# A change to a kernel

A Trainium2 kernel in raw Bass. Each change is traced through the code before it is run; then its result is given, and at the end why.

## The inputs

The reference program's inputs, by name, type and shape:

~~~text
x: float32 [64, 64, 512]
itok_B_0_6: int32 [64]
itok_B_1_198: int32 [64]
cond_1: float32 [64, 1]
itok_B_0_7: int32 [64]
L0_cond_W: float32 [512, 512]
L0_cond_A: float32 [8, 16, 512]
L0_cond_Bm: float32 [8, 512, 16]
L0_cond_scalings: float32 [8]
L1_cond_weights: float32 [200, 64, 64]
L2_cond_Wq: float32 [512, 512]
L2_cond_Wk: float32 [512, 512]
L2_cond_Wv: float32 [512, 512]
L2_cond_Wo: float32 [512, 512]
L3_cond_weights: float32 [8, 64, 64]
~~~

## The kernel

This version passes the check below. Parts that the changes do not touch are left out, as marked.

~~~python
import math
from contextlib import ExitStack
import concourse.bass as bass
from concourse import mybir
F32 = mybir.dt.float32
F32R = mybir.dt.float32r
I32 = mybir.dt.int32
ALU = mybir.AluOpType
ACT = mybir.ActivationFunctionType
AX = mybir.AxisListType
P = 128
SEQS, S, D = 64, 64, 512
NC = D // P
TILES = 2
PT = TILES * P
PAIRS = SEQS * S // PT
PSEQ = PT // S
SEQT = P // S
HEADS, HD = 16, 32
JG = P // HD
HG = 2
ADAPTERS, RANK = 8, 16
MASKED = -1.0e30
BETA_MAX = 4.0
BANK = 512
# ... lines 26 to 40 stand in the diff
        def sem(name):
            return ctx.enter_context(nc.semaphore(name))
# ... lines 43 to 49 stand in the diff
        scal_rows = sb("scal_rows", [P, 1])
        own_rows = sb("own_rows", [PSEQ * RANK, PSEQ])
        own_half = sb("own_half", [PSEQ * RANK, SEQT])
# ... lines 53 to 65 left out
        w_hi = sb("w_hi", [P, NW, NC, D], F32R)
        w_lo = sb("w_lo", [P, NW, NC, D], F32R)
# ... lines 68 to 74 left out
        a_sel = sb("a_sel", [P, NC, PSEQ * RANK])
        b_sel = sb("b_sel", [3 * SEQT * RANK, TILES, D], F32R)
        xa_low = sb("xa_low", [PSEQ * RANK, P])
        xa_sum = sb("xa_sum", [PSEQ * RANK, P])
        xa = sb("xa", [PSEQ * RANK, P])
# ... lines 80 to 88 stand in the diff
        qT = qkT[:, 0]
        kT = qkT[:, 1]
        v = sb("v", [P, TILES, D])
        probs = sb("probs", [P, HG, HEADS * S])
        row_max = sb("row_max", [P, HG, HEADS])
        row_sum = sb("row_sum", [P, HG, HEADS])
        row_inv = sb("row_inv", [P, HG, HEADS])
        probsT = sb("probsT", [P, HG, HEADS * S])
        attnT_hi = sb("attnT_hi", [P, NC, PT], F32R)
        attnT_lo = sb("attnT_lo", [P, NC, PT], F32R)
# ... lines 99 to 103 left out
        w3_in = sb("w3_in", [P, TILES, S])
# ... lines 105 to 121 left out
        bank = [banks[:, b * BANK:(b + 1) * BANK] for b in range(8)]
# ... lines 123 to 144 left out
        w3_loaded = sem("w3_loaded")
# ... lines 146 to 163 left out
        av_mm = sem("av_mm")
# ... lines 165 to 172 left out
        xa_summed = sem("xa_summed")
        xa_scaled = sem("xa_scaled")
        xa_hi_done = sem("xa_hi_done")
        xa_hi_placed = sem("xa_hi_placed")
        xa_lo_placed = sem("xa_lo_placed")
        x0_copied_act = sem("x0_copied_act")
# ... lines 179 to 185 stand in the diff
        k_copied_dve = sem("k_copied_dve")
        q_scaled = sem("q_scaled")
        v_copied = sem("v_copied")
# ... lines 189 to 191 left out
        exp_done = sem("exp_done")
        sum_done = sem("sum_done")
        inv_done = sem("inv_done")
# ... lines 195 to 202 stand in the diff
        y_copied_dve = sem("y_copied_dve")
        w1_ready = sem("w1_ready")
        w3_ready = sem("w3_ready")
        GROUP_A, GROUP_B = 4, 5
        GROUPS_OF = {W0: range(0, 4), WK: range(6, 10), WQ: range(10, 14), WV: range(14, 18), WO: range(18, 22)}
# ... lines 208 to 218 left out
        def key_columns(m, t, r):
            at = (m // 2 * TILES + t) * P + r * S
            return slice(at, at + S)
        def own_tokens(t, r):
            return slice(t * P + r * S, t * P + (r + 1) * S)
# ... lines 224 to 230 stand in the diff
            return ap.rearrange("q (p c) -> q c p", c=NC)
        def in_chunks(ap):
            return ap.rearrange("p (c n) -> p c n", n=P)
        def after(i, n):
            return not isinstance(i, int) or 0 <= i + n < PAIRS
        def out_banks(i):
            return OUT if after(i, 1) else MIX
        def last_attn(ap, t, r):
            return ap.rearrange("p m (t b s) -> p m t b s", t=TILES, b=SEQT)[:, :, t, r]
        def last_attn_bank(t, r):
            return bank[SC[TILES * t + r]][:, 0:PT].rearrange("p (m s) -> p m s", m=NC)
# ... lines 242 to 244 left out
        def in_steps(engine, step):
# ... lines 246 to 248 left out
            for i in range(LAST_ALIKE + 1, PAIRS):
                step(i)
        @block.sync
        def _(sp):
            sp.sem_inc(y_stored, 1)
# ... lines 254 to 261 stand in the diff
            def gather_b(at):
                for n in range(PSEQ):
                    t, b = divmod(n, SEQT)
                    for k, part in enumerate((0, 0, 1)):
                        row = (k * SEQT + b) * RANK
                        sp.dma_start(b_sel[row:row + RANK, t, :].bitcast(F32),
                                     b_parts[part, bass.ds(at[n] * RANK, RANK), :]).then_inc(b_loaded, 16)
            def load_x(i):
                for g in range(JG):
# ... lines 271 to 276 stand in the diff
                sp.dma_start(out_v[i] if isinstance(i, int)
                             else out_v[bass.ds(i, 1)].rearrange("a p t d -> (a p) t d"), y).then_inc(y_stored, 16)
            sp.dma_start(idx0_row[:], idx0.rearrange("(a n) -> a n", a=1)).then_inc(idx0_loaded, 16)
            sp.dma_start(scal_row[:], scal.rearrange("(a n) -> a n", a=1)).then_inc(scal_loaded, 16)
            sp.dma_start(cond_row[:], cond.rearrange("n a -> a n")).then_inc(cond_loaded, 16)
            sp.dma_start(a_nat, A.rearrange("n r d -> (n r) d")).then_inc(a_loaded, 16)
            sp.dma_start(idx1_row[:], idx1.rearrange("(a n) -> a n", a=1)).then_inc(w1_loaded, 16)
            sp.dma_start(idx3_row[:], idx3.rearrange("(a n) -> a n", a=1)).then_inc(w3_loaded, 16)
            sp.wait_ge(w1_loaded, 16)
            gather(w1_in, w1, pair_indices(idx1_row, w1.shape[0], 0), w1_loaded, False)
            sp.wait_ge(idx0_loaded, 16)
            adapters_of_pair1 = pair_indices(idx0_row, ADAPTERS, 1)
            load_x(1)
            sp.wait_ge(turned_lo, GROUP_B + 1)
            for part, b_part in enumerate((b_hi, b_lo)):
                sp.dma_start(b_parts[part], b_part[:].bitcast(F32)).then_inc(b_parts_stored, 16)
            sp.wait_ge(w3_loaded, 16)
            gather(w3_in, w3, pair_indices(idx3_row, w3.shape[0], 0), w3_loaded, True)
            sp.wait_ge(b_parts_stored, 16 * 2)
            gather_b(adapters_of_pair1)
            def gather_w1(i):
                at = pair_indices(idx1_row, w1.shape[0], i)
                sp.wait_ge(w1_ready, i)
                gather(w1_in, w1, at, w1_loaded, False)
            def turned_in(i):
                sp.wait_ge(x_turned, i - 1)
                load_x(i)
            def gather_own_b(i):
                at = pair_indices(idx0_row, ADAPTERS, i)
                sp.wait_ge(x0_mm, TILES * i)
# ... lines 307 to 326 stand in the diff
                if t == 1:
                    sp.wait_ge(y_copied_dve, PAIRS)
                sp.dma_start(out_v[PAIRS - 1][:, t, :], y[:, t, :]).then_inc(y_stored, 16)
            sp.wait_ge(y_stored, 1 + 16 * (PAIRS + 1))
        @block.tensor
        def _(pe):
# ... lines 333 to 347 left out
            def turn_part(k, dc):
                if dc == 0:
                    if k == W0:
                        pe.wait_ge(diag_added, 1)
                    else:
                        pe.wait_ge(w_loaded[k], 16)
                turn(GROUPS_OF[k][dc], pieces_of(k, dc))
# ... lines 355 to 361 left out
            def spread_rows():
# ... lines 363 to 365 left out
                at = 0
# ... lines 367 to 378 left out
            def first_adapters_up():
                pe.wait_ge(turned_lo, GROUP_B + 1)
                pe.wait_ge(xa_first_split, 1)
                for t in range(TILES):
                    for xa_part, b_part in ((xa_first_hi, b_hi), (xa_first_hi, b_lo), (xa_first_lo, b_hi)):
# ... lines 384 to 395 stand in the diff
                last.then_inc(xa_mm, 1)
            def layer0_part(t, c):
                nc.tensor.matmul(bank[MIX[t]][:], xT_hi[:, c, tok(t)], w_hi[:, W0, c, :],
                                 start=(c == 0), stop=False)
                nc.tensor.matmul(bank[MIX[t]][:], xT_hi[:, c, tok(t)], w_lo[:, W0, c, :],
# ... lines 401 to 403 left out
            def layer0(i):
                pe.wait_ge(xT_split, i)
                for t in range(TILES):
                    for c in range(NC):
                        layer0_part(t, c)
                    adapters_up(i, t)
            def adapters_up(i, t):
                if t == 0:
                    pe.wait_ge(b_loaded, 16 * 3 * PSEQ * i)
# ... lines 413 to 421 left out
            def layer1_ready(i):
                pe.wait_ge(w1_ready, i + 1)
                pe.wait_ge(x0_copied_act, i + 1)
                pe.wait_ge(x0_copied_dve, i + 1)
            def layer1():
                mix(x0, w1_own, MIX, x1_mm)
            def turn_x1(i, t, pieces):
                for c in pieces:
                    last = nc.tensor.transpose(bank[X1T[t]][:, c * P:(c + 1) * P],
                                               x1[:, t, c * P:(c + 1) * P], ident[:])
                if pieces[-1] == NC - 1:
                    last.then_inc(x1T_mm, 1)
# ... lines 434 to 445 left out
            def key_part(i, m):
                last = project_T(WK, MIX, m, split=TILES * (i + 1) if m == 0 else None)
                if m % 2 == 1:
                    last.then_inc(k_mm, 1)
            def query_part(m):
                last = project_T(WQ, Q, m)
# ... lines 452 to 462 stand in the diff
                        nc.tensor.matmul(bank[OUT[t]][:], x1T_hi[:, c, tok(t)], w_lo[:, WV, c, :],
                                         start=False, stop=False)
                        last = nc.tensor.matmul(bank[OUT[t]][:], x1T_lo[:, c, tok(t)], w_hi[:, WV, c, :],
                                                start=False, stop=(c == NC - 1))
                    last.then_inc(v_mm, 1)
            def scores(i):
                for mm, k_copied in enumerate((k_copied_act, k_copied_dve)):
                    pe.wait_ge(k_copied, i + 1)
                    pe.wait_ge(q_scaled, 2 * i + mm + 1)
                    for t in range(TILES):
                        for r in range(SEQT):
                            for h in range(2):
                                for j in range(JG):
                                    m, rows = 2 * mm + h, slice(j * HD, (j + 1) * HD)
# ... lines 477 to 480 left out
            def turn_probs(i, g, pieces):
                for at in pieces:
                    n, c = divmod(at, NC)
                    last = nc.tensor.transpose(bank[SC[2 * g + n]][:, c * P:(c + 1) * P],
                                               probs[:, g, at * P:(at + 1) * P], ident[:])
                    if at % NC == NC - 1:
                        last.then_inc(pT_mm, 1)
            def pT_copied(i, groups):
                pe.wait_ge(pT_copied_act, HG * i + groups)
                pe.wait_ge(pT_copied_dve, HG * i + groups)
            def attend():
                for t in range(TILES):
                    for m in range(NC):
                        for r in range(SEQT):
                            for j in range(JG):
                                at = j % 2 * BANK + (m // 2 * TILES + t) * P + m % 2 * S
                                head = (JG * m + j) * HD
                                last = nc.tensor.matmul(
                                    attn_bank(r)[j * HD:(j + 1) * HD, m, t, :], v[half(r), t, head:head + HD],
                                    probsT[half(r), j // 2, at:at + S], start=True, stop=True)
                last.then_inc(av_mm, 1)
            def attend_last():
                for t in range(TILES):
                    for m in range(NC):
                        for r in range(SEQT):
                            for j in range(JG):
                                at = j % 2 * BANK + (m // 2 * TILES + t) * P + m % 2 * S
                                head = (JG * m + j) * HD
                                last = nc.tensor.matmul(
                                    last_attn_bank(t, r)[j * HD:(j + 1) * HD, m, :], v[half(r), t, head:head + HD],
                                    probsT[half(r), j // 2, at:at + S], start=True, stop=True)
                    last.then_inc(av_mm, 1)
# ... lines 513 to 521 stand in the diff
                    nc.tensor.matmul(at[:], attnT_hi[:, c, tok(t)], w_lo[:, WO, c, :], start=False, stop=False)
                if not after(i, 1):
                    pe.wait_ge(attn_split, SEQT * (i + t + 1))
                elif t == 0:
                    pe.wait_ge(attn_split, SEQT * (i + 1))
# ... lines 527 to 530 left out
            def layer3_ready(i):
                pe.wait_ge(w3_ready, i + 1)
                pe.wait_ge(x2_added, TILES * (i + 1))
            def layer3(i):
                mix(x2, w3_own, out_banks(i), y_mm)
# ... lines 536 to 597 stand in the diff
            spread_rows()
            for c in range(NC):
                if c == NC - 1:
                    pe.wait_ge(first_copied, TILES)
                turn_part(W0, c)
# ... lines 603 to 606 left out
            for c in range(NC):
                pe.wait_ge(turned_lo, GROUPS_OF[W0][c] + 1)
# ... lines 609 to 625 left out
            pe.wait_ge(turned_lo, GROUPS_OF[WK][-1] + 1)
            turn_x1(0, 0, range(NC))
            pe.wait_ge(x1_copied_dve, 1)
# ... lines 629 to 631 left out
            pe.wait_ge(x1_hi_done, TILES)
            for m in range(NC):
                key_part(0, m)
                if m == 0:
                    pe.wait_ge(tables_done, PSEQ)
                else:
                    turn_part(WV, m)
            pe.wait_ge(turned_lo, GROUPS_OF[WQ][-1] + 1)
            for m in range(NC):
                if m == 2:
# ... lines 642 to 647 stand in the diff
            for t in range(TILES):
                layer2_out(PAIRS - 1, t)
            pe.wait_ge(w3_ready, PAIRS)
            pe.wait_ge(x2_added, TILES * (PAIRS - 1) + 1)
            for r in range(SEQT):
                nc.tensor.matmul(bank[MIX[0]][half(r), :], w3_own[half(r), 0, :], x2[half(r), 0, :],
                                 start=True, stop=True).then_inc(y_mm, 1)
            pe.wait_ge(x2_added, TILES * PAIRS)
            pe.wait_ge(y_copied_act, PAIRS - 1)
# ... lines 657 to 662 left out
        def _(act):
            def copy(dst, src):
                return nc.scalar.activation(dst, src, ACT.Copy)
# ... lines 666 to 671 left out
            def take_hi(g, dst, src=None):
                act.wait_ge(turned, g + 1)
                copy(dst, bank_of_group(g) if src is None else src).then_inc(turned_hi, 1)
            def x_hi(i):
                act.wait_ge(x_turned, i)
                if not (isinstance(i, int) and i == 1):
                    act.wait_ge(x0_mm, TILES * i)
                copy(xT_hi[:], xT[:]).then_inc(xT_hi_done, 1)
            def select_a(i):
                if not (isinstance(i, int) and i == 0):
                    act.wait_ge(xa_mm, i)
                for n in range(PSEQ):
                    at = act.value_load(idx0_row[0:1, bass.ds(i * PSEQ + n, 1)], min_val=0, max_val=ADAPTERS - 1)
                    last = copy(a_sel[:, :, n * RANK:(n + 1) * RANK], a_all[:, :, bass.ds(at * RANK, RANK)])
                last.then_inc(a_ready, 1)
            def xa_low_part(i):
                act.wait_ge(xa_mm, i + 1)
                copy(xa_low[:], bank[DOWN][half(1), 0:P]).then_inc(xa_low_done, 1)
            def xa_hi_part(i):
                act.wait_ge(xa_scaled, i)
                copy(xa_hi[:], xa[:]).then_inc(xa_hi_done, 1)
# ... lines 693 to 696 left out
                for t in range(TILES):
                    for part in (0, 2):
                        last = copy(xa_parts[part * n:(part + 1) * n, t, :], xa_hi[t * n:(t + 1) * n, :])
                last.then_inc(xa_hi_placed, 1)
            def x0_copy(i):
                act.wait_ge(x0_mm, TILES * i + 1)
# ... lines 703 to 709 stand in the diff
                for t in range(TILES):
                    act.wait_ge(x1T_mm, TILES * i + t + 1)
                    copy(x1T_hi[:, :, tok(t)], in_chunks(bank[X1T[t]])).then_inc(x1_hi_done, 1)
            def copy_k(i):
                act.wait_ge(k_mm, 2 * i + 1)
                copy(kT[:, 0:2, :], bank[MIX[0]].rearrange("p (m n) -> p m n", n=PT)).then_inc(k_copied_act, 1)
            def copy_v(i, t):
                act.wait_ge(v_mm, TILES * i + t + 1)
                copy(v[:, t, :], bank[OUT[t]]).then_inc(v_copied, 1)
            def exp(i, g):
                act.wait_ge(s_less_max, HG * i + g + 1)
                nc.scalar.activation(probs[:, g, :], probs[:, g, :], ACT.Exp).then_inc(exp_done, 1)
            def copy_pT(i, g):
                act.wait_ge(pT_mm, 2 * (HG * i + g) + 2)
                copy(probsT[:, g, BANK:2 * BANK], bank[SC[2 * g + 1]]).then_inc(pT_copied_act, 1)
            def copy_y(i):
                act.wait_ge(y_stored, 1 + 16 * i)
                act.wait_ge(y_mm, TILES * SEQT * i + SEQT)
                copy(y[:, 0, :], bank[out_banks(i)[0]]).then_inc(y_copied_act, 1)
            def step(i):
                prev, nxt, nxt2 = after(i, -1), after(i, 1), after(i, 2)
                if nxt2:
                    select_a(i + 2)
# ... lines 733 to 769 stand in the diff
            for t in range(TILES):
                act.wait_ge(xT_mm, t + 1)
                copy(xT_hi[:, :, tok(t)], in_chunks(bank[SC[t]])).then_inc(first_hi_done, 1)
            load_w(WK, Wk)
            for t in range(TILES):
                act.wait_ge(first_lo_done, t + 1)
                copy(xT[:, :, tok(t)], in_chunks(bank[SC[t]])).then_inc(first_copied, 1)
# ... lines 777 to 784 left out
            copy(xa_first_hi, xa_first).then_inc(xa_first_hi_done, 1)
# ... lines 786 to 815 left out
        def _(dve):
            def copy(dst, src):
                return nc.vector.tensor_copy(dst, src)
            def rest(dst, whole, hi):
                return nc.vector.tensor_tensor(dst, whole, hi.bitcast(F32), ALU.subtract)
            def take_lo(g, dst, hi, src=None):
                dve.wait_ge(turned_hi, g + 1)
                rest(dst, bank_of_group(g) if src is None else src, hi).then_inc(turned_lo, 1)
            def turn_x(i):
                dve.wait_ge(x_loaded, 16 * JG * i)
                dve.wait_ge(xa_mm, i)
                nc.vector.transpose(xT[:].rearrange("p c (b j) -> p b c j", j=SQ),
                                    x_in[:].rearrange("p b (e c) -> p b c e", c=NC)).then_inc(x_turned, 1)
            def x_lo(i):
                dve.wait_ge(xT_hi_done, i)
                rest(xT_lo[:], xT[:], xT_hi[:]).then_inc(xT_split, 1)
            def sum_xa(i):
                dve.wait_ge(xa_low_done, i)
                nc.vector.tensor_tensor(xa_sum[:], bank[DOWN][half(0), 0:P], xa_low[:], ALU.add)\
                    .then_inc(xa_summed, 1)
            def scale_xa(i):
                dve.wait_ge(xa_summed, i)
                nc.vector.tensor_tensor(
                    xa[:].rearrange("p (b s) -> p b s", s=S), xa_sum[:].rearrange("p (b s) -> p b s", s=S),
                    own_half[:].unsqueeze(2).to_broadcast([PSEQ * RANK, SEQT, S]), ALU.mult).then_inc(xa_scaled, 1)
            def xa_lo_part(i):
                dve.wait_ge(xa_hi_done, i)
                if not (isinstance(i, int) and i == 0):
                    dve.wait_ge(x0_mm, TILES * i)
                n = SEQT * RANK
                for t in range(TILES):
                    rows = slice(t * n, (t + 1) * n)
                    last = rest(xa_parts[n:2 * n, t, :], xa[rows, :], xa_hi[rows, :])
                last.then_inc(xa_lo_placed, 1)
            def x0_copy(i):
                dve.wait_ge(x0_mm, TILES * (i + 1))
# ... lines 852 to 858 stand in the diff
                for t in range(TILES):
                    dve.wait_ge(x1_hi_done, TILES * i + t + 1)
                    rest(x1T_lo[:, :, tok(t)], in_chunks(bank[X1T[t]]), x1T_hi[:, :, tok(t)]).then_inc(x1_split, 1)
            def copy_k(i):
                dve.wait_ge(k_mm, 2 * (i + 1))
                copy(kT[:, 2:4, :], bank[MIX[1]].rearrange("p (m n) -> p m n", n=PT)).then_inc(k_copied_dve, 1)
            def scale_q(i):
                for n in range(2):
                    dve.wait_ge(q_mm, 2 * i + n + 1)
                    nc.vector.tensor_tensor(
                        qT[:, 2 * n:2 * n + 2, :].rearrange("p m (q s) -> p m q s", s=S),
                        bank[Q[n]].rearrange("p (m q s) -> p m q s", m=2, s=S),
                        beta[:, bass.ds(i * PSEQ, PSEQ)].unsqueeze(1).unsqueeze(3)
                        .to_broadcast([P, 2, PSEQ, S]), ALU.mult).then_inc(q_scaled, 1)
            def mask_and_max(i, g):
# ... lines 874 to 879 left out
                dve.wait_ge(s_masked, HG * i + g + 1)
                nc.vector.tensor_reduce(row_max[:, g, :], heads(probs[:, g, :]), AX.X, ALU.max).then_inc(s_max, 1)
            def sums(i, g):
                dve.wait_ge(exp_done, HG * i + g + 1)
                nc.vector.tensor_reduce(row_sum[:, g, :], heads(probs[:, g, :]), AX.X, ALU.add).then_inc(sum_done, 1)
                dve.wait_ge(sum_done, HG * i + g + 1)
                nc.vector.reciprocal(row_inv[:, g, :], row_sum[:, g, :]).then_inc(inv_done, 1)
                if g == 1:
                    dve.wait_ge(inv_done, HG * i + g + 1)
                    nc.vector.tensor_tensor(heads(probs[:, g, :]), heads(probs[:, g, :]),
                                            row_inv[:, g, :].unsqueeze(2).to_broadcast([P, HEADS, S]),
                                            ALU.mult).then_inc(probs_done[g], 1)
            def copy_y(i):
                dve.wait_ge(y_stored, 1 + 16 * i)
# ... lines 894 to 900 stand in the diff
                dve.wait_ge(pT_mm, 2 * (HG * i + g) + 1)
                copy(probsT[:, g, 0:BANK], bank[SC[2 * g]]).then_inc(pT_copied_dve, 1)
            def step(i):
                prev, nxt, nxt2 = after(i, -1), after(i, 1), after(i, 2)
                for g in range(HG):
# ... lines 906 to 956 stand in the diff
            dve.wait_ge(idx0_loaded, 16)
            copy(idx0_first[:], idx0_row[:, 0:PSEQ]).then_inc(idx0_cast, 1)
            for t in range(TILES):
                dve.wait_ge(first_hi_done, t + 1)
                rest(xT_lo[:, :, tok(t)], in_chunks(bank[SC[t]]), xT_hi[:, :, tok(t)]).then_inc(first_lo_done, 1)
# ... lines 962 to 966 left out
            nc.vector.tensor_reduce(adapter_from[:], from_adapter[:], AX.X, ALU.add).then_inc(adapter_step, 1)
# ... lines 968 to 1023 left out
            copy(y[:, 1, 0:HALF_D], bank[MIX[1]][:, 0:HALF_D]).then_inc(y_copied_dve, 1)
        @block.gpsimd
        def _(pool):
# ... lines 1027 to 1029 left out
            def build_w1(i):
                if not (isinstance(i, int) and i == 0):
                    pool.wait_ge(x1_mm, TILES * SEQT * i)
                pool.wait_ge(w1_loaded, 16 * (1 + PSEQ) + 16 * PSEQ * i)
                add_identity(w1_own, w1_in).then_inc(w1_ready, 1)
            def build_w3(i):
                if not (isinstance(i, int) and i == 0):
                    pool.wait_ge(y_mm, TILES * SEQT * i)
                pool.wait_ge(w3_loaded, 16 * (1 + PSEQ) + 16 * PSEQ * i)
                add_identity(w3_own, w3_in).then_inc(w3_ready, 1)
# ... lines 1040 to 1064 stand in the diff
            nc.gpsimd.memset(own_rows[:], 1.0).then_inc(consts_step, 1)
            pool.wait_ge(ident_step, 1)
            nc.gpsimd.affine_select(out=ident[:], in_=ident[:], compare_op=ALU.not_equal, fill=1.0, base=0,
# ... lines 1068 to 1071 left out
            nc.gpsimd.affine_select(out=own_rows[:], in_=own_rows[:], compare_op=ALU.is_ge, fill=0.0, base=0,
                                    pattern=[[-RANK, PSEQ]], channel_multiplier=1).then_inc(consts_step, 1)
# ... lines 1074 to 1118 left out
~~~

## The check

Each version is built for the chip and then run in the instruction-level simulator with its race detector on. The run must end, and the outputs must be finite and agree with the reference within bounds. A version can fail by a data race, a semaphore race, a deadlock, NaN or inf, wrong values, a read of memory that it has not written, or a refusal by the build. The simulator fills memory that was never written with NaN and refuses most reads of bytes that still belong to an earlier tile. The race detector takes semaphore waits and drains, with what follows from them, as order. Queue order serves between TensorE's matmuls and transposes, except in the row-tile case below; on another engine it does not order a compute instruction's write after an earlier compute instruction's read, whatever the distance. It also counts as data races, when nothing orders them, two engines on one PSUM bank and 32-partition quadrant, reads included; two matmuls from different row tiles of one tiling mode into one bank and quadrant; and two Pool instructions in which different Q7 cores both read or both write the same 16 partitions, the cores being counted from each operand's start partition. A wait on an engine's compute instruction covers its earlier compute instructions. Most reads of SBUF or PSUM bytes last written under another tensor's name are refused, padding included.

## Change 1, to the kernel above

~~~diff
--- before.py
+++ after.py
@@ -26,15 +26,16 @@
 NW = 5
 W0, WQ, WK, WV, WO = range(NW)
 OUT, MIX, SC = (0, 1), (2, 3), (4, 5, 6, 7)
-X1T, Q = SC[0:2], (OUT[0], MIX[0])
+X1T, Q, AT = SC[0:2], (OUT[0], MIX[0]), (OUT[1], MIX[1])
 SQ = 32
 BLOCKS = PT // SQ
-DOWN = OUT[1]
+DOWN = MIX[1]
 def cond_resid_kernel(nc, x, idx0, idx1, cond, idx3, W, A, Bm, scal, w1, Wq, Wk, Wv, Wo, w3, out):
     x_v = x.rearrange("(i t b) s d -> i (b s) t d", t=TILES, b=SEQT)
     x_blocks = x.rearrange("(i q) (h j) (g n) -> i g j (q h) n", q=PSEQ, j=SQ, g=JG)
     out_v = out.rearrange("(i t b) s d -> i (b s) t d", t=TILES, b=SEQT)
     b_parts = nc.dram_tensor("b_parts", [2, ADAPTERS * RANK, D], F32, kind="Internal").ap()
+    x1_rows = nc.dram_tensor("x1_rows", [PAIRS, TILES, P, D], F32, kind="Internal").ap()
     with ExitStack() as ctx:
         def sb(name, shape, dt=F32):
             return ctx.enter_context(nc.sbuf_tensor(name, shape, dt))
@@ -43,7 +44,6 @@
         ctx.enter_context(nc.allow_non_contiguous_dma(reason="a few small tables are loaded once"))
         ident = sb("ident", [P, P])
         own = sb("own", [P, S])
-        zero = sb("zero", [P, TILES])
         mask = sb("mask", [P, S])
         block_mask = sb("block_mask", [P, P])
         idx0_row = sb("idx0_row", [1, SEQS], I32)
@@ -80,9 +80,8 @@
         xa_hi = sb("xa_hi", [PSEQ * RANK, P], F32R)
         xa_parts = sb("xa_parts", [3 * SEQT * RANK, TILES, P], F32R)
         x0 = sb("x0", [P, TILES, D])
-        x1_both = sb("x1_both", [P, 2, TILES, D])
-        x1 = x1_both[:, 0]
-        x1_kept = x1_both[:, 1]
+        x1 = sb("x1", [P, TILES, D])
+        x1_kept = sb("x1_kept", [P, TILES, D])
         x1T_hi = sb("x1T_hi", [P, NC, PT], F32R)
         x1T_lo = sb("x1T_lo", [P, NC, PT], F32R)
         qkT = sb("qkT", [P, 2, NC, PT])
@@ -179,7 +178,8 @@
         x0_copied_dve = sem("x0_copied_dve")
         x1_copied_act = sem("x1_copied_act")
         x1_copied_dve = sem("x1_copied_dve")
-        x1_kept_done = sem("x1_kept_done")
+        x1_stored = sem("x1_stored")
+        x1_kept_loaded = sem("x1_kept_loaded")
         x1_hi_done = sem("x1_hi_done")
         x1_split = sem("x1_split")
         k_copied_act = sem("k_copied_act")
@@ -195,8 +195,8 @@
         probs_done = [sem(f"probs_done{g}") for g in range(HG)]
         pT_copied_act = sem("pT_copied_act")
         pT_copied_dve = sem("pT_copied_dve")
-        attn_hi_done_act = sem("attn_hi_done_act")
-        attn_hi_done_dve = sem("attn_hi_done_dve")
+        attn_hi_done = sem("attn_hi_done")
+        last_hi_done = sem("last_hi_done")
         attn_split = sem("attn_split")
         x2_added = sem("x2_added")
         y_copied_act = sem("y_copied_act")
@@ -224,7 +224,7 @@
         def attn_of(ap, r):
             return ap.rearrange("p m (t b s) -> p b m t s", t=TILES, b=SEQT)[:, r]
         def attn_bank(r):
-            return bank[OUT[r]].rearrange("p (m t s) -> p m t s", m=NC, t=TILES)
+            return bank[AT[r]].rearrange("p (m t s) -> p m t s", m=NC, t=TILES)
         def every_fourth(ap, c):
             return ap.rearrange("q (p c) -> q c p", c=NC)[:, c, :]
         def in_rows_of_b(ap):
@@ -254,8 +254,8 @@
             def pair_indices(row, rows, i):
                 return [sp.value_load(row[0:1, bass.ds(i * PSEQ + n, 1)], min_val=0, max_val=rows - 1)
                         for n in range(PSEQ)]
-            def gather(dst, table, at, arrived, moved):
-                for n in range(PSEQ):
+            def gather(dst, table, at, arrived, moved, which=range(PSEQ)):
+                for n in which:
                     t, b = divmod(n, SEQT)
                     sp.dma_start(dst[half(b ^ t if moved else b), t, :],
                                  table[bass.ds(at[n], 1), :, :].rearrange("a c e -> (a c) e")).then_inc(arrived, 16)
@@ -271,6 +271,19 @@
                     sp.dma_start(x_in[g * SQ:(g + 1) * SQ], x_blocks[i, g] if isinstance(i, int)
                                  else x_blocks[bass.ds(i, 1), g].rearrange("a j b n -> (a j) b n"))\
                         .then_inc(x_loaded, 16)
+            def one_pair(ap, i):
+                rows = ap[i] if isinstance(i, int) else ap[bass.ds(i, 1)].rearrange("a t p d -> (a t) p d")
+                return rows.rearrange("t p d -> p t d")
+            def store_x1(i):
+                sp.wait_ge(x1_copied_act, i + 1)
+                sp.wait_ge(x1_copied_dve, i + 1)
+                sp.dma_start(one_pair(x1_rows, i), x1[:]).then_inc(x1_stored, 16)
+            def load_x1_rows(i):
+                if after(i, -1):
+                    sp.wait_ge(x2_added, TILES * i)
+                else:
+                    sp.wait_ge(x1_stored, 16)
+                sp.dma_start(x1_kept[:], one_pair(x1_rows, i)).then_inc(x1_kept_loaded, 16)
             def store_y(i):
                 sp.wait_ge(y_copied_act, i + 1)
                 sp.wait_ge(y_copied_dve, i + 1)
@@ -307,20 +320,26 @@
                 gather_b(at)
             gather_w1(1)
             turned_in(2)
+            store_x1(0)
             gather_w1(2)
             def step(i):
                 if after(i, 2):
                     gather_own_b(i + 2)
+                if after(i, 1):
+                    store_x1(i + 1)
+                if after(i, 3):
+                    gather_w1(i + 3)
+                load_x1_rows(i)
+                if after(i, 3):
+                    turned_in(i + 3)
                 if after(i, -1):
                     store_y(i - 1)
-                if after(i, 3):
-                    turned_in(i + 3)
                 if after(i, 1):
                     at3 = pair_indices(idx3_row, w3.shape[0], i + 1)
                     sp.wait_ge(w3_ready, i + 1)
-                    gather(w3_in, w3, at3, w3_loaded, True)
-                if after(i, 3):
-                    gather_w1(i + 3)
+                    gather(w3_in, w3, at3, w3_loaded, True, range(PSEQ - 1))
+                    sp.wait_ge(x1_stored, 16 * (i + 2))
+                    gather(w3_in, w3, at3, w3_loaded, True, range(PSEQ - 1, PSEQ))
             in_steps(sp, step)
             for t in range(TILES):
                 sp.wait_ge(y_copied_act, PAIRS + t)
@@ -384,12 +403,14 @@
                         last = nc.tensor.matmul(bank[MIX[t]][:], xa_part[:, tok(t)], b_part[:],
                                                 start=False, stop=xa_part is xa_first_lo)
                     last.then_inc(x0_mm, 1)
-            def adapters_down(i):
+            def adapters_down(i, x2_of=None):
                 pe.wait_ge(a_ready, i)
                 pe.wait_ge(x_turned, i)
                 n = SEQT * RANK
                 for c in range(NC):
                     for t in range(TILES):
+                        if x2_of is not None and (c, t) == (NC - 1, TILES - 1):
+                            layer3_ready(x2_of)
                         at = (c % 2 * TILES + t) * n
                         last = nc.tensor.matmul(bank[DOWN][at:at + n, 0:P], a_sel[:, c, t * n:(t + 1) * n],
                                                 xT[:, c, tok(t)], start=(c < 2), stop=(c >= 2))
@@ -452,11 +473,9 @@
                 if m % 2 == 1:
                     last.then_inc(q_mm, 1)
             def values(i):
-                if after(i, -1):
-                    pe.wait_ge(attn_split, SEQT * i)
-                for t in range(TILES):
-                    if t == 1 and after(i, 1):
-                        pe.wait_ge(xa_summed, i + 1)
+                for t in range(TILES):
+                    if t == 1 and after(i, -1):
+                        pe.wait_ge(attn_split, SEQT * i)
                     for c in range(NC):
                         nc.tensor.matmul(bank[OUT[t]][:], x1T_hi[:, c, tok(t)], w_hi[:, WV, c, :],
                                          start=(c == 0), stop=False)
@@ -513,9 +532,11 @@
             def layer2_out(i, t):
                 if after(i, 1):
                     pe.wait_ge(v_copied, TILES * (i + 1) + t + 1)
-                if t == 0 or not after(i, 1):
-                    pe.wait_ge(attn_hi_done_act, i + t + 1)
-                    pe.wait_ge(attn_hi_done_dve, i + t + 1)
+                    if t == 0:
+                        pe.wait_ge(attn_hi_done, SEQT * (i + 1))
+                else:
+                    pe.wait_ge(attn_hi_done, SEQT * i + t + 1)
+                    pe.wait_ge(last_hi_done, t + 1)
                 at = bank[out_banks(i)[t]]
                 for c in range(NC):
                     nc.tensor.matmul(at[:], attnT_hi[:, c, tok(t)], w_hi[:, WO, c, :], start=(c == 0), stop=False)
@@ -536,62 +557,75 @@
             def step(i):
                 prev, nxt, nxt2 = after(i, -1), after(i, 1), after(i, 2)
                 values(i)
-                if prev:
-                    for t in range(TILES):
-                        layer2_out(i - 1, t)
-                if nxt:
-                    layer0(i + 1)
-                if prev and nxt:
-                    layer3_ready(i - 1)
+                if not nxt:
+                    last_step(i)
+                    return
+                layer0(i + 1)
                 pe.wait_ge(probs_done[0], i + 1)
                 turn_probs(i, 0, range(7))
-                if nxt:
-                    layer1_ready(i + 1)
+                layer1_ready(i + 1)
                 turn_probs(i, 0, range(7, 8))
-                if nxt:
-                    if prev:
-                        layer3(i - 1)
-                    layer1()
+                layer1()
                 pe.wait_ge(probs_done[1], i + 1)
-                turn_probs(i, 1, range(7))
-                if not nxt:
-                    layer3_ready(i - 1)
-                turn_probs(i, 1, range(7, 8))
-                if not nxt:
-                    layer3(i - 1)
-                    pT_copied(i, HG)
-                    attend_last()
-                    return
+                turn_probs(i, 1, range(8))
                 pT_copied(i, 1)
                 pe.wait_ge(x1_copied_act, i + 2)
                 turn_x1(i + 1, 0, range(NC))
                 pe.wait_ge(x1_copied_dve, i + 2)
-                turn_x1(i + 1, 1, range(NC - 1))
+                if prev and not nxt2:
+                    turn_x1(i + 1, 1, range(NC - 1))
+                else:
+                    turn_x1(i + 1, 1, range(NC))
+                if prev:
+                    for t in range(TILES):
+                        layer2_out(i - 1, t)
+                if nxt2:
+                    adapters_down(i + 2, x2_of=i - 1 if prev else None)
+                elif prev:
+                    layer3_ready(i - 1)
+                    turn_x1(i + 1, 1, range(NC - 1, NC))
+                if prev:
+                    layer3(i - 1)
+                pe.wait_ge(x1_hi_done, TILES * (i + 2))
+                for m in range(NC):
+                    if m == 2 and nxt2:
+                        pe.wait_ge(xa_summed, i + 2)
+                    key_part(i + 1, m)
+                    if not prev and m > 1:
+                        if m == 2:
+                            pT_copied(0, HG)
+                        turn_part(WO, m - 2)
                 if prev:
                     pe.wait_ge(y_copied_act, i)
-                    pe.wait_ge(y_copied_dve, i)
                 else:
                     pe.wait_ge(v_copied, TILES)
-                pT_copied(i, HG)
-                turn_x1(i + 1, 1, range(NC - 1, NC))
-                attend()
-                pe.wait_ge(x1_hi_done, TILES * (i + 2))
-                for m in range(NC):
-                    key_part(i + 1, m)
-                    if not prev and m > 1:
-                        turn_part(WO, m - 2)
-                pe.wait_ge(attn_split, SEQT * (i + 1))
                 for m in range(NC):
                     if m == 2:
                         pe.wait_ge(k_copied_act, i + 2)
+                    if m == 3:
+                        pe.wait_ge(k_copied_dve, i + 2)
+                        pT_copied(i, HG)
+                        if prev:
+                            pe.wait_ge(y_copied_dve, i)
                     query_part(m)
                     if not prev and m < 2:
                         turn_part(WO, m + 2)
-                if nxt2:
-                    adapters_down(i + 2)
+                attend()
                 if not prev:
                     pe.wait_ge(turned_lo, GROUPS_OF[WO][-1] + 1)
                 scores(i + 1)
+            def last_step(i):
+                for t in range(TILES):
+                    layer2_out(i - 1, t)
+                pe.wait_ge(probs_done[0], i + 1)
+                turn_probs(i, 0, range(8))
+                pe.wait_ge(probs_done[1], i + 1)
+                turn_probs(i, 1, range(7))
+                layer3_ready(i - 1)
+                turn_probs(i, 1, range(7, 8))
+                layer3(i - 1)
+                pT_copied(i, HG)
+                attend_last()
             pe.wait_ge(ident_step, 2)
             turn_first_x()
             pe.wait_ge(consts_step, 13)
@@ -642,6 +676,7 @@
                     pe.wait_ge(k_copied_act, 1)
                 query_part(m)
             pe.wait_ge(turned_lo, GROUPS_OF[WV][-1] + 1)
+            pe.wait_ge(k_copied_dve, 1)
             adapters_down(1)
             scores(0)
             in_steps(pe, step)
@@ -703,7 +738,7 @@
                 copy(x0[:, 0, :], bank[MIX[0]]).then_inc(x0_copied_act, 1)
             def x1_copy(i):
                 if not (isinstance(i, int) and i == 0):
-                    act.wait_ge(x1_kept_done, i)
+                    act.wait_ge(x1_stored, 16 * i)
                 act.wait_ge(x1_mm, TILES * SEQT * i + SEQT)
                 copy(x1[:, 0, :], bank[MIX[0]]).then_inc(x1_copied_act, 1)
             def x1T_hi_part(i):
@@ -733,37 +768,37 @@
                 for g in range(HG):
                     copy_v(i, g)
                     exp(i, g)
-                if nxt:
-                    x0_copy(i + 1)
+                if not nxt:
+                    last_step(i)
+                    return
+                x0_copy(i + 1)
                 copy_pT(i, 0)
-                if not nxt:
-                    copy_pT(i, 1)
+                x1_copy(i + 1)
+                copy_pT(i, 1)
+                x1T_hi_part(i + 1)
+                if nxt2:
+                    x_hi(i + 2)
                 if prev:
                     copy_y(i - 1)
-                if nxt:
-                    x1_copy(i + 1)
-                    copy_pT(i, 1)
-                if nxt:
-                    x1T_hi_part(i + 1)
-                if not nxt:
-                    for t in range(TILES):
-                        act.wait_ge(av_mm, i + t + 1)
-                        copy(last_attn(attnT_hi[:], t, 0), last_attn_bank(t, 0)).then_inc(attn_hi_done_act, 1)
-                    return
+                if nxt2:
+                    xa_low_part(i + 2)
+                    xa_hi_part(i + 2)
+                if not prev:
+                    take_hi(GROUPS_OF[WO][0], w_hi[:, WO, 0, :])
+                copy_k(i + 1)
+                if not prev:
+                    for c in range(1, NC):
+                        take_hi(GROUPS_OF[WO][c], w_hi[:, WO, c, :])
                 act.wait_ge(av_mm, i + 1)
-                copy(attn_of(attnT_hi[:], 0), attn_bank(0)).then_inc(attn_hi_done_act, 1)
-                if nxt2:
-                    x_hi(i + 2)
-                if nxt:
-                    if not prev:
-                        take_hi(GROUPS_OF[WO][0], w_hi[:, WO, 0, :])
-                    copy_k(i + 1)
-                    if not prev:
-                        for c in range(1, NC):
-                            take_hi(GROUPS_OF[WO][c], w_hi[:, WO, c, :])
-                    if nxt2:
-                        xa_low_part(i + 2)
-                        xa_hi_part(i + 2)
+                for r in range(SEQT):
+                    copy(attn_of(attnT_hi[:], r), attn_bank(r)).then_inc(attn_hi_done, 1)
+            def last_step(i):
+                for g in range(HG):
+                    copy_pT(i, g)
+                copy_y(i - 1)
+                for t in range(TILES):
+                    act.wait_ge(av_mm, i + t + 1)
+                    copy(last_attn(attnT_hi[:], t, 0), last_attn_bank(t, 0)).then_inc(attn_hi_done, 1)
             def take_matrix(k):
                 for c, g in enumerate(GROUPS_OF[k]):
                     take_hi(g, w_hi[:, k, c, :])
@@ -852,7 +887,7 @@
                 copy(x0[:, 1, :], bank[MIX[1]]).then_inc(x0_copied_dve, 1)
             def x1_copy(i):
                 if not (isinstance(i, int) and i == 0):
-                    dve.wait_ge(x1_kept_done, i)
+                    dve.wait_ge(x1_stored, 16 * i)
                 dve.wait_ge(x1_mm, TILES * SEQT * (i + 1))
                 copy(x1[:, 1, :], bank[MIX[1]]).then_inc(x1_copied_dve, 1)
             def x1T_lo_part(i):
@@ -894,7 +929,7 @@
                 dve.wait_ge(y_mm, TILES * SEQT * (i + 1))
                 copy(y[:, 1, :], bank[out_banks(i)[1]]).then_inc(y_copied_dve, 1)
             def add_x1(i, t):
-                dve.wait_ge(x1_kept_done, i + 1)
+                dve.wait_ge(x1_kept_loaded, 16 * (i + 1))
                 dve.wait_ge(x2_mm, TILES * i + t + 1)
                 nc.vector.tensor_tensor(x2[:, t, :], bank[out_banks(i)[t]], x1_kept[:, t, :], ALU.add).then_inc(x2_added, 1)
             def copy_pT(i, g):
@@ -906,51 +941,53 @@
                     mask_and_max(i, g)
                 for g in range(HG):
                     sums(i, g)
+                if not nxt:
+                    last_step(i)
+                    return
+                x0_copy(i + 1)
+                copy_pT(i, 0)
+                x1_copy(i + 1)
+                copy_pT(i, 1)
+                x1T_lo_part(i + 1)
+                if nxt2:
+                    turn_x(i + 2)
                 if prev:
                     for t in range(TILES):
                         add_x1(i - 1, t)
-                if nxt:
-                    x0_copy(i + 1)
-                copy_pT(i, 0)
-                if not nxt:
-                    copy_pT(i, 1)
+                if nxt2:
+                    sum_xa(i + 2)
+                    scale_xa(i + 2)
                 if prev:
                     copy_y(i - 1)
-                if nxt:
-                    x1_copy(i + 1)
-                    copy_pT(i, 1)
-                if nxt:
-                    x1T_lo_part(i + 1)
-                if not nxt:
-                    for t in range(TILES):
-                        dve.wait_ge(av_mm, i + t + 1)
-                        copy(last_attn(attnT_hi[:], t, 1), last_attn_bank(t, 1)).then_inc(attn_hi_done_dve, 1)
-                        for r, done in enumerate((attn_hi_done_act, attn_hi_done_dve)):
-                            dve.wait_ge(done, i + t + 1)
-                            rest(last_attn(attnT_lo[:], t, r), last_attn_bank(t, r),
-                                 last_attn(attnT_hi[:], t, r)).then_inc(attn_split, 1)
-                    return
-                dve.wait_ge(av_mm, i + 1)
-                copy(attn_of(attnT_hi[:], 1), attn_bank(1)).then_inc(attn_hi_done_dve, 1)
-                for r, done in enumerate((attn_hi_done_act, attn_hi_done_dve)):
-                    dve.wait_ge(done, i + 1)
+                if nxt2:
+                    xa_lo_part(i + 2)
+                    x_lo(i + 2)
+                if not prev:
+                    for c in range(2):
+                        take_lo(GROUPS_OF[WO][c], w_lo[:, WO, c, :], w_hi[:, WO, c, :])
+                copy_k(i + 1)
+                if not prev:
+                    for c in range(2, NC):
+                        take_lo(GROUPS_OF[WO][c], w_lo[:, WO, c, :], w_hi[:, WO, c, :])
+                scale_q(i + 1)
+                for r in range(SEQT):
+                    dve.wait_ge(attn_hi_done, SEQT * i + r + 1)
                     rest(attn_of(attnT_lo[:], r), attn_bank(r), attn_of(attnT_hi[:], r)).then_inc(attn_split, 1)
-                if nxt2:
-                    turn_x(i + 2)
-                    x_lo(i + 2)
-                if nxt:
-                    if not prev:
-                        for c in range(2):
-                            take_lo(GROUPS_OF[WO][c], w_lo[:, WO, c, :], w_hi[:, WO, c, :])
-                    copy_k(i + 1)
-                    if not prev:
-                        for c in range(2, NC):
-                            take_lo(GROUPS_OF[WO][c], w_lo[:, WO, c, :], w_hi[:, WO, c, :])
-                    scale_q(i + 1)
-                    if nxt2:
-                        sum_xa(i + 2)
-                        scale_xa(i + 2)
-                        xa_lo_part(i + 2)
+            def last_step(i):
+                for t in range(TILES):
+                    add_x1(i - 1, t)
+                for g in range(HG):
+                    copy_pT(i, g)
+                copy_y(i - 1)
+                for t in range(TILES):
+                    dve.wait_ge(av_mm, i + t + 1)
+                    copy(last_attn(attnT_hi[:], t, 1), last_attn_bank(t, 1)).then_inc(last_hi_done, 1)
+                    dve.wait_ge(attn_hi_done, SEQT * i + t + 1)
+                    rest(last_attn(attnT_lo[:], t, 0), last_attn_bank(t, 0), last_attn(attnT_hi[:], t, 0))\
+                        .then_inc(attn_split, 1)
+                    dve.wait_ge(last_hi_done, t + 1)
+                    rest(last_attn(attnT_lo[:], t, 1), last_attn_bank(t, 1), last_attn(attnT_hi[:], t, 1))\
+                        .then_inc(attn_split, 1)
             def take_matrix(k):
                 for c, g in enumerate(GROUPS_OF[k]):
                     take_lo(g, w_lo[:, k, c, :], w_hi[:, k, c, :])
@@ -1040,25 +1077,16 @@
             def with_rows(op, g, rows, done):
                 nc.gpsimd.tensor_tensor(heads(probs[:, g, :]), heads(probs[:, g, :]),
                                         rows[:, g, :].unsqueeze(2).to_broadcast([P, HEADS, S]), op).then_inc(done, 1)
-            def keep_x1(i):
-                if after(i, -1):
-                    pool.wait_ge(x2_added, TILES * i)
-                pool.wait_ge(x1_copied_act, i + 1)
-                pool.wait_ge(x1_copied_dve, i + 1)
-                nc.gpsimd.tensor_tensor(x1_kept, x1, zero[:].unsqueeze(2).to_broadcast([P, TILES, D]), ALU.add)\
-                    .then_inc(x1_kept_done, 1)
             def step(i):
                 for g in range(HG):
                     pool.wait_ge(s_max, HG * i + g + 1)
                     with_rows(ALU.subtract, g, row_max, s_less_max)
                 pool.wait_ge(inv_done, HG * i + 1)
                 with_rows(ALU.mult, 0, row_inv, probs_done[0])
-                keep_x1(i)
-                build_w3(i)
                 if after(i, 2):
                     build_w1(i + 2)
+                build_w3(i)
             nc.gpsimd.memset(ident[:], 0.0).then_inc(ident_step, 1)
-            nc.gpsimd.memset(zero[:], 0.0)
             nc.gpsimd.memset(one_row[:], 1.0)
             nc.gpsimd.memset(from_adapter[:], 1.0).then_inc(consts_step, 1)
             nc.gpsimd.memset(block_mask[:], 0.0).then_inc(consts_step, 1)
~~~

### Trace

1. Hunks in order.
- Constants: `AT` = banks (1, 3); `DOWN` moves from bank 1 to bank 3; new DRAM buffer `x1_rows`.
- Buffers: `zero` goes; `x1` and `x1_kept` become two tensors of the same total size.
- Semaphores: `x1_kept_done` becomes `x1_stored` and `x1_kept_loaded`; `attn_hi_done_act/dve` become `attn_hi_done` and `last_hi_done`.
- `attn_bank` uses `AT`; `gather` takes `which`.
- SP: adds `one_pair`, `store_x1`, `load_x1_rows`; reorders its step; splits the w3 gather.
- PE: `adapters_down` takes `x2_of`; `values` waits differently; `layer2_out` has new waits; the step is reordered, with a `last_step`; a prelude wait on `k_copied_dve` is added.
- ACT: `x1_copy` waits on `x1_stored`; step reordered; ACT now copies both attention halves.
- DVE: the same wait; `add_x1` waits on `x1_kept_loaded`; step reordered.
- Pool: `keep_x1` removed; `build_w1` now precedes `build_w3`.

2. Does the DRAM round trip race? `store_x1(i)` gives `x1_stored` 16 per pair. SP step 0 issues `store_x1(1)` before `load_x1_rows(0)` waits only for 16. `store_x1(1)` waits for `x1_copied_act` 2, and ACT's `x1_copy(1)` waited for `x1_stored` 16, so store 0 was complete and the counts cannot mix. For i = 7, the load needs store 7. SP step 6 ran `sp.wait_ge(x1_stored, 16 * (i + 2))` = 128 = 16*8 before its last w3 gather. For i = 15, step 14 waited for 256. The Trainium skill's DMA page requires the full completion count before a dependent DMA is issued, and these waits supply it.

3. Can `x1_kept` be overwritten early? `load_x1_rows(i)` waits for `x2_added` 2i, so both `add_x1(i-1, t)` reads are over. `add_x1(i-1)` waits for 16*i, only one load being outstanding. `x1` itself is rewritten after `x1_stored` 16*i. Its transposes precede later work: PE runs `turn_x1(i)` before the next `layer1`, whose `x1_mm` the copies await. No race here.

4. Bank 3 as `DOWN`. In step i, `adapters_down(i + 2)` follows `x1_copied_dve` i+2, so x1 has been read. `key_part` m = 2 writes bank 3 after `xa_summed` i+2, and `sum_xa` itself follows `xa_low_done`, covering ACT's read. In the prelude, `k_copied_dve` 1 guards it. `layer0(1)` reaches t = 1 after `adapters_up(1, 0)`, whose waits beyond `b_loaded` are left out; the verdict does not rest on them.

5. Banks 1 and 3 for attention. `attend` in step i writes them after `k_copied_dve` i+2 and `y_copied_dve` i (or, in step 0, `v_copied` 2). In step i+1, `values` t = 1 waits for `attn_split` 2(i+1), before writing bank 1, and before `layer0` writes bank 3. Both reads (ACT copy, DVE `rest`) precede that count.

6. `xT` reuse, since `x_lo` moved late. `turn_x(i + 2)` follows DVE's `x0_copy(i + 1)`, which waits for `x0_mm` 2(i+2). PE's `layer0(i + 1)` waited for `xT_split` i+1, the increment of `x_lo(i + 1)`. The earlier read is therefore complete through PE, not by queue order alone.

7. Progress in step 0. PE: values, `layer0(1)`, probs, `layer1`, `turn_x1(1)` in full (since `prev` is false), `adapters_down(2)` with `x2_of` None, keys with WO turns. DVE: `x0_copy`, `copy_pT`, `x1_copy`, `copy_pT`, `x1T_lo_part(1)`, `turn_x(2)`, `sum_xa(2)`. ACT feeds both in that order. `take_lo` of WO 0 and 1 comes before DVE's `copy_k(1)`, but PE issues those turns without needing `k_copied_dve`, which it awaits only at query m = 3. This advances.

8. Progress in a middle step, i = 7 (`prev`, `nxt`, `nxt2` true). PE runs `turn_x1(8, 1, range(NC))`, so `x1T_mm` reaches 18. ACT raises `x1_hi_done` to 18, DVE passes `x1T_lo_part(8)`, runs `turn_x(9)`, then `add_x1(6)` after PE's `layer2_out(6, t)`. PE waits in `layer3_ready(6)` inside `adapters_down(9)` for `x2_added` 14, which those adds give. Advances.

9. Progress in step 14. PAIRS = 4096/256 = 16, so `after(14, 1)` is true and `after(14, 2)` is 16 < 16, false. The `after` function gives false only for an int; steps past `LAST_ALIKE` are ints. A symbolic step 14 would ask for `select_a(16)`, outside the pairs, so the tail case must be the one built. PE takes `if prev and not nxt2: turn_x1(i + 1, 1, range(NC - 1))`. `turn_x1` increments only `if pieces[-1] == NC - 1`; here `pieces[-1]` = 2, so t = 1 gives no increment. `x1T_mm` stands at 2*15 + 1 = 31.
 PE then runs `layer2_out(13, 0)` and `(13, 1)`, and reaches `layer3_ready(13)`: `pe.wait_ge(x2_added, TILES * (i + 1))` = 28. Only afterwards comes `turn_x1(15, 1, range(3, 4))`, which would bring `x1T_mm` to 32.

10. Who brings `x2_added` to 28? `add_x1(13, t)` on DVE. After step 13, whose adds are for pair 12, it is 26. DVE's step 14 is `x0_copy(15)`, `copy_pT(14, 0)`, `x1_copy(15)`, `copy_pT(14, 1)`, `x1T_lo_part(15)`, and only then `for t in range(TILES): add_x1(i - 1, t)`. At t = 1, `x1T_lo_part(15)` waits for `x1_hi_done` 2*15 + 1 + 1 = 32. ACT gives the 32nd in `x1T_hi_part(15)` after `act.wait_ge(x1T_mm, TILES * i + t + 1)` = 32.

11. Is there another way out? `x1_hi_done` and `x1T_mm` rise by two per pair, as prelude `x1_hi_done` TILES confirms, so there is no surplus. `x2_added` has only the increment in `add_x1`. DVE waits run in its instruction stream, so the adds cannot pass the blocked wait. The cycle is PE (`x2_added` 28) → DVE (`x1_hi_done` 32) → ACT (`x1T_mm` 32) → PE. In the old order DVE ran `add_x1` before `x1T_lo_part`, and PE took `layer3_ready` well before this turn.

12. Remaining places. In the last pair, `attn_hi_done` reaches 30 + t + 1, `last_hi_done` t + 1, and `attn_split` 32 then 34; the PE waits match. SP's `load_x1_rows(14)` waits for `x2_added` 28 and stalls as well, as a consequence. `zero` has no remaining printed reader. Space barely changes.

13. Weighing: the DRAM path, bank moves and reuse of `xT` close in the printed lines, but for the waits of `adapters_up` that step 4 leaves open. The step 14 cycle does not depend on timing, and no fault was found that certainly comes before it. The forecast is a deadlock in the next-to-last step, with PE, ACT and DVE waiting on each other.

Verdict before the run: it deadlocks (chance of passing: 3 in 100).

### Result

The version deadlocked.

~~~text
DeadlockException: Deadlock detected!
simulate(): machine quiescent with 42 timeline(s) still parked — deadlock:
  core 0 I-1103: parked on SemWait { wait: SyncWait { sync_type: semaphore, id: 184, ant_name: Some("x2_added"), wait_mode: sem_ge_imm, wait_value: Some(28), wait_reg: None }, receive_overhead_ns: 0 }
  core 0 I-2782: parked on SemWait { wait: SyncWait { sync_type: semaphore, id: 184, ant_name: Some("x2_added"), wait_mode: sem_ge_imm, wait_value: Some(28), wait_reg: None }, receive_overhead_ns: 29 }
  core 0 I-3772: parked on SemWait { wait: SyncWait { sync_type: semaphore, id: 139, ant_name: Some("x1T_mm"), wait_mode: sem_ge_imm, wait_valu
~~~

## Trying a fix

Steps 9 to 11 found this cycle: the printed `x2_added` 28 is PE's `layer3_ready(13)`, with SP's load stalled alike; `x1T_mm`, its count cut off, is likely ACT's wait for 32. Turning the last piece before `layer3_ready` breaks it.

~~~diff
--- before.py
+++ after.py
@@ -573,8 +573,5 @@
                 turn_x1(i + 1, 0, range(NC))
                 pe.wait_ge(x1_copied_dve, i + 2)
-                if prev and not nxt2:
-                    turn_x1(i + 1, 1, range(NC - 1))
-                else:
-                    turn_x1(i + 1, 1, range(NC))
+                turn_x1(i + 1, 1, range(NC))
                 if prev:
                     for t in range(TILES):
@@ -584,5 +581,4 @@
                 elif prev:
                     layer3_ready(i - 1)
-                    turn_x1(i + 1, 1, range(NC - 1, NC))
                 if prev:
                     layer3(i - 1)
~~~

Step 14 now turns x1 as step 13 does, so `x1T_mm` and then `x1_hi_done` reach 32 before PE waits, and DVE proceeds to `add_x1(13)`. No count or space changes. In `last_step`, `add_x1(14)` precedes DVE's `copy_pT`, so the wait before its last probability turn closes no cycle. The remaining risk is a fault in the tail or left-out lines that the deadlock hid; the printed counts there agree. Chance of passing: 85 in 100.

The patched version passed the check.

The patch cures the fault: the check ran to its end, so step 14 and the last step go through. It gives up the last x1 turn held back to stand between `layer3_ready(13)` and `layer3(13)`; the rest of the change stays. The try says that `x1_hi_done` reaches 32 before PE waits, but nothing orders that: PE issues the whole turn before its wait, and ACT may give the 32nd count while PE already waits, since that count needs no later instruction of PE. Naming ACT as the `x1T_mm` waiter was marked likely; the only printed code that waits on it is ACT's `x1T_hi_part`, though the count stays cut off in the message. The patched version was not run on a chip.

## Why change 1 failed

The rule comes from the code: a wait cannot end when an increment that it needs stands behind a wait that cannot end before it. The old kernel also held back the last piece, but there DVE ran `add_x1` before `x1T_lo_part`, and PE took `layer3_ready` before this turn. The failing version was not run on a chip; the Trainium skill's page on hangs names unsatisfiable semaphore waits as a cause, so a chip would hang too.

The trace in hindsight. Steps 9 and 10 decided it, and recounted, both hold. Step 9 inferred that step 14 is built with an int, since `LAST_ALIKE` is left out; the printed immediate wait value supports this. Step 4 left the further waits of `adapters_up` open. The pass of the patched version shows no complaint of the check there or in the DRAM round trip and bank moves, and settles nothing about a chip.

To carry over. When work is moved behind another wait on its engine, check that no increment which that wait needs stands behind a wait for the moved work, on any engine and in every branch, those that only one trip takes included.
